# A change to a kernel

A Trainium2 kernel in raw Bass. Each change is traced through the code before it is run; then its result is given, and at the end why.

## The inputs

From the reference program:

~~~python
kernel_name = 'mk_cond_resid_d4_seqx_r2_62f061'
~~~

The reference program's inputs, by name, type and shape:

~~~text
x: float32 [2, 2048, 512]
cond_1024: float32 [2, 512]
L0_cond_Wx: float32 [512, 512]
L0_cond_Wh: float32 [512, 512]
L0_cond_b: float32 [512]
L2_cond_W_ih: float32 [512, 512]
L2_cond_W_hh: float32 [512, 512]
L2_cond_b_ih: float32 [512]
L2_cond_b_hh: float32 [512]
L3_cond_Wz: float32 [1024, 512]
L3_cond_bz: float32 [512]
L3_cond_Wr: float32 [1024, 512]
L3_cond_br: float32 [512]
L3_cond_Wh: float32 [1024, 512]
L3_cond_bh: float32 [512]
L3_cond_Wp: float32 [512, 512]
L3_cond_bp: float32 [512]
~~~

## The kernel

This version passes the check below.

~~~python
import concourse.bass as bass
from concourse import mybir
from contextlib import ExitStack
B, T, D = 2, 2048, 512
P = 128
QUAD = 32
NJ = P // QUAD
KT = D // P
STEPS = QUAD // B
ROWS = STEPS * B
CHUNKS = T // STEPS
PROP = 4
LAG = 2
GROUPS = STEPS // PROP
HALF = STEPS // 2
PARTS = 3
def cond_resid_kernel(nc, xT, condT, w_rnn_x, w_rnn_h, b_rnn, w_ih, w_hh, b_ih, b_hh,
                      w_rc_x, w_z_x, w_r_h, w_z_h, w_c_h, b_rcz, w_p, b_p, rnn_spill, gates_spill, out):
    fp32, bf16 = mybir.dt.float32, mybir.dt.bfloat16
    ALU = mybir.AluOpType
    ACT = mybir.ActivationFunctionType
    ctx = ExitStack()
    with ctx:
        def sb(name, *free, dtype=fp32):
            return ctx.enter_context(nc.sbuf_tensor(name, [P, *free], dtype))[:]
        def sem(name):
            return ctx.enter_context(nc.semaphore(name))
        rnn_x = sb("rnn_x", KT, D)
        rnn_h = sb("rnn_h", KT, NJ, P)
        rnn_h_parts = sb("rnn_h_parts", KT, NJ, PARTS, P, dtype=bf16)
        ih = sb("ih", KT, D)
        hh = sb("hh", KT, D)
        rc_x = sb("rc_x", KT, NJ, 2 * P)
        z_x = sb("z_x", KT, D)
        r_h = sb("r_h", KT, D)
        z_h = sb("z_h", KT, D)
        c_h = sb("c_h", KT, D)
        prop_w = sb("prop_w", KT, D)
        bias_ih = sb("bias_ih", KT)
        bias_hh = sb("bias_hh", KT)
        bias_rnn = sb("bias_rnn", P)
        bias_rcz = sb("bias_rcz", 3, P)
        bias_p = sb("bias_p", P)
        zeros = sb("zeros", QUAD)
        cond = sb("cond", KT, B)
        ones = sb("ones", QUAD)
        x_next = sb("x_next", KT, ROWS)
        x_mid = sb("x_mid", KT, ROWS)
        rnn_hist = sb("rnn_hist", KT, ROWS)
        rnn_rows = sb("rnn_rows", P)
        gates_rows = sb("gates_rows", 3, P)
        rnn_seeds = sb("rnn_seeds", STEPS, PARTS, P)
        gates_seeds = sb("gates_seeds", STEPS, 3, P)
        x1 = sb("x1", KT, ROWS)
        qx = sb("qx", KT, ROWS)
        qx_half = sb("qx_half", 2, ROWS)
        qx_sum = sb("qx_sum", ROWS)
        logit = sb("logit", ROWS)
        top = sb("top", STEPS)
        shifted = sb("shifted", ROWS)
        expd = sb("expd", ROWS)
        denom = sb("denom", STEPS)
        inv = sb("inv", STEPS)
        weight = sb("weight", ROWS)
        weight1 = sb("weight1", ROWS)
        x2 = sb("x2", KT, ROWS)
        mid_T = sb("mid_T", KT, ROWS)
        mid_pre = sb("mid_pre", KT, ROWS)
        mid_tanh = sb("mid_tanh", KT, ROWS)
        x3_new = sb("x3_new", KT, ROWS)
        x3 = sb("x3", KT, ROWS)
        y = sb("y", KT, ROWS)
        h_term = sb("h_term", KT, B)
        h_term_a = sb("h_term_a", KT, B)
        h_term_T = sb("h_term_T", KT, QUAD)
        l_parts = sb("l_parts", KT, PARTS, B, dtype=bf16)
        l_rest = sb("l_rest", KT, B)
        l_T = sb("l_T", PARTS * P)
        l_pre = sb("l_pre", KT, B)
        r_tanh, z_tanh = sb("r_tanh", KT, B), sb("z_tanh", KT, B)
        h_half = sb("h_half", KT, B)
        rh = sb("rh", KT, B)
        one_less_z = sb("one_less_z", KT, B)
        h_prop = sb("h_prop", KT, B)
        scan_mul = sb("scan_mul", KT, B, 2)
        scan_add = sb("scan_add", KT, B, 2)
        gru_hist = sb("gru_hist", STEPS, KT, B, 2)
        def bank(name):
            return ctx.enter_context(nc.psum_tensor(name, [P, 512], fp32))
        ps_r, ps_z, ps_c, ps_l, ps_p, ps_logit, ps_mid, ps_proj = (
            bank(n) for n in ("ps_r", "ps_z", "ps_c", "ps_l", "ps_p", "ps_logit", "ps_mid", "ps_proj"))
        r_T, z_T, c_T, p_T = (ps[:, P:2 * P].rearrange("p (k r) -> p k r", k=KT) for ps in (ps_r, ps_z, ps_c, ps_p))
        loaded_rnn, loaded_ih, loaded_gru = sem("loaded_rnn"), sem("loaded_ih"), sem("loaded_gru")
        x_next_loaded, x_mid_loaded, stored = sem("x_next_loaded"), sem("x_mid_loaded"), sem("stored")
        banks_clear, banks_open, ones_set, states_set = sem("banks_clear"), sem("banks_open"), sem("ones_set"), sem("states_set")
        h_term_product, h_term_T_done = sem("h_term_product"), sem("h_term_T_done")
        h_term_a_done, h_term_ready = sem("h_term_a_done"), sem("h_term_ready")
        l_seeded, l_product, l_T_done, l_pre_done, l_tanh_done = (
            sem(n) for n in ("l_seeded", "l_product", "l_T_done", "l_pre_done", "l_tanh_done"))
        l_high_done, l_rest_done, l_middle_done, l_ready = (sem(n) for n in ("l_high_done", "l_rest_done", "l_middle_done", "l_ready"))
        weight_parts = sem("weight_parts")
        r_seeded, r_product, r_T_done, r_tanh_done = (sem(n) for n in ("r_seeded", "r_product", "r_T_done", "r_tanh_done"))
        z_seeded, z_product, z_T_done, z_tanh_done = (sem(n) for n in ("z_seeded", "z_product", "z_T_done", "z_tanh_done"))
        c_seeded, c_product, c_T_done, c_tanh_done = (sem(n) for n in ("c_seeded", "c_product", "c_T_done", "c_tanh_done"))
        h_half_done, rh_ready, z_done, one_less_z_done, kept_done, h_ready = (
            sem(n) for n in ("h_half_done", "rh_ready", "z_done", "one_less_z_done", "kept_done", "h_ready"))
        p_seeded, p_product, p_T_done, p_ready = (sem(n) for n in ("p_seeded", "p_product", "p_T_done", "p_ready"))
        x1_done, qx_done, qx_half_done, qx_sum_done = (sem(n) for n in ("x1_done", "qx_done", "qx_half_done", "qx_sum_done"))
        logit_product, logit_done, top_done, shifted_done = (sem(n) for n in ("logit_product", "logit_done", "top_done", "shifted_done"))
        expd_done, denom_done, inv_done, weight_done = (sem(n) for n in ("expd_done", "denom_done", "inv_done", "weight_done"))
        weight1_done, x2_done, mid_product, mid_T_done = (sem(n) for n in ("weight1_done", "x2_done", "mid_product", "mid_T_done"))
        mid_pre_done, mid_tanh_done, x3_new_done, rc_in_product = (sem(n) for n in ("mid_pre_done", "mid_tanh_done", "x3_new_done", "rc_in_product"))
        rc_rows_done, z_in_product, z_rows_done = (sem(n) for n in ("rc_rows_done", "z_in_product", "z_rows_done"))
        rnn_in_product, rnn_rows_done = sem("rnn_in_product"), sem("rnn_rows_done")
        rnn_spilled, gates_spilled, seeds_clear = sem("rnn_spilled"), sem("gates_spilled"), sem("seeds_clear")
        rnn_fetched = [sem("rnn_fetched_0"), sem("rnn_fetched_1")]
        gates_fetched = [sem("gates_fetched_0"), sem("gates_fetched_1")]
        y_ready, x3_ready = sem("y_ready"), sem("x3_ready")
        def after(engine, semaphore, count):
            if not isinstance(count, int) or count > 0:
                engine.wait_ge(semaphore, count)
        def parts(i):
            if not isinstance(i, int):
                return True, True, True, True
            return i < CHUNKS, 1 <= i <= CHUNKS, LAG <= i, i + 2 < CHUNKS
        def next_rnn(i):
            return not isinstance(i, int) or i + 1 < CHUNKS
        def next_gru(i):
            return not isinstance(i, int) or LAG <= i + 1 < CHUNKS + LAG
        def last_step(i, u):
            return isinstance(i, int) and i == CHUNKS + LAG - 1 and u == STEPS - 1
        def all_iterations(engine, iteration):
            for i in range(LAG + 1):
                iteration(i)
            with engine.Fori(LAG + 1, CHUNKS - 2) as i:
                iteration(i)
            for i in range(CHUNKS - 2, CHUNKS + LAG):
                iteration(i)
        block = ctx.enter_context(nc.Block())
        @block.sync
        def _(sp):
            sp.dma_start(x_next[:, :, :], xT[0, :, :, :]).then_inc(x_next_loaded, 16)
            for tile, dram in ((rnn_x, w_rnn_x), (bias_rnn, b_rnn), (cond, condT), (rnn_h.rearrange("p k j n -> p k (j n)"), w_rnn_h)):
                sp.dma_start(tile, dram).then_inc(loaded_rnn, 16)
            sp.dma_start(x_mid[:, :, :], xT[0, :, :, :]).then_inc(x_mid_loaded, 16)
            for tile, dram in ((hh, w_hh), (bias_ih, b_ih), (bias_hh, b_hh), (ih, w_ih)):
                sp.dma_start(tile, dram).then_inc(loaded_ih, 16)
            def spill_rnn(chunk):
                sp.wait_ge(rnn_rows_done, chunk + 1)
                for half in range(2):
                    after(sp, rnn_fetched[half], 16 * B * chunk)
                sp.dma_start(rnn_spill, rnn_rows[:, :]).then_inc(rnn_spilled, 16)
            def fetch_rnn(chunk, half):
                steps = slice(HALF * half, HALF * (half + 1))
                sp.wait_ge(rnn_spilled, 16 * (chunk + 1))
                after(sp, l_seeded, STEPS * chunk - STEPS + HALF * (half + 1))
                for b in range(B):
                    sp.dma_start(rnn_seeds[b:P:QUAD, steps, 0, :], rnn_spill.rearrange("(j t b) n -> j t b n", j=NJ, b=B)[:, steps, b, :])\
                      .then_inc(rnn_fetched[half], 16)
            def fetch_gates(chunk, half):
                steps = slice(HALF * half, HALF * (half + 1))
                sp.wait_ge(gates_spilled, 16 * (chunk + 1))
                for seeded in (r_seeded, z_seeded, c_seeded):
                    after(sp, seeded, STEPS * chunk - STEPS + HALF * (half + 1))
                for b in range(B):
                    sp.dma_start(gates_seeds[b:P:QUAD, steps, :, :],
                                 gates_spill.rearrange("(j t b) g n -> j t b g n", j=NJ, b=B)[:, steps, b, :, :])\
                      .then_inc(gates_fetched[half], 16)
            sp.wait_ge(rnn_in_product, 1)
            sp.dma_start(x_next[:, :, :], xT[1, :, :, :]).then_inc(x_next_loaded, 16)
            sp.wait_ge(seeds_clear, 3)
            spill_rnn(0)
            fetch_rnn(0, 0)
            fetch_rnn(0, 1)
            for tile, dram in ((rc_x, w_rc_x), (z_x, w_z_x), (bias_rcz, b_rcz), (bias_p, b_p), (r_h, w_r_h), (z_h, w_z_h),
                               (c_h, w_c_h), (prop_w, w_p)):
                sp.dma_start(tile, dram).then_inc(loaded_gru, 16)
            def iteration(i):
                rnn, mid, gru, proj = parts(i)
                if proj:
                    sp.wait_ge(rnn_in_product, i + 2)
                    sp.dma_start(x_next[:, :, :], xT[i + 2, :, :, :]).then_inc(x_next_loaded, 16)
                if mid and (not isinstance(i, int) or i < CHUNKS):
                    sp.wait_ge(x1_done, i)
                    sp.dma_start(x_mid[:, :, :], xT[i, :, :, :]).then_inc(x_mid_loaded, 16)
                if next_rnn(i):
                    spill_rnn(i + 1)
                    fetch_rnn(i + 1, 0)
                if mid:
                    sp.wait_ge(rc_rows_done, i)
                    sp.wait_ge(z_rows_done, i)
                    for half in range(2):
                        after(sp, gates_fetched[half], 16 * B * (i - 1))
                    sp.dma_start(gates_spill, gates_rows[:, :, :]).then_inc(gates_spilled, 16)
                    fetch_gates(i - 1, 0)
                    fetch_gates(i - 1, 1)
                if next_rnn(i):
                    fetch_rnn(i + 1, 1)
                if gru:
                    sp.wait_ge(y_ready, i - LAG + 1)
                    sp.dma_start(out[i - LAG, :, :, :], y[:, :, :]).then_inc(stored, 16)
            all_iterations(sp, iteration)
            sp.wait_ge(stored, 16 * CHUNKS)
        @block.gpsimd
        def _(pool):
            tt = nc.gpsimd.tensor_tensor
            nc.gpsimd.memset(ones[:, :], 1.0).then_inc(ones_set, 1)
            nc.gpsimd.memset(rnn_seeds[:, :, :, :], 0.0).then_inc(seeds_clear, 1)
            nc.gpsimd.memset(gates_seeds[:, :, :, :], 0.0).then_inc(seeds_clear, 1)
            nc.gpsimd.memset(zeros[:, :], 0.0).then_inc(seeds_clear, 1)
            pool.wait_ge(loaded_rnn, 16 * 4)
            pool.wait_ge(loaded_ih, 16 * 4)
            pool.wait_ge(h_term_T_done, 1)
            tt(h_term_a[:, :, :], h_term_T[:, :, 0:B], bias_hh[:, :].unsqueeze(2).to_broadcast([P, KT, B]), ALU.add).then_inc(h_term_a_done, 1)
            pool.wait_ge(h_term_a_done, 1)
            tt(h_term[:, :, :], h_term_a[:, :, :], bias_ih[:, :].unsqueeze(2).to_broadcast([P, KT, B]), ALU.add).then_inc(h_term_ready, 1)
            pool.wait_ge(h_term_ready, 1)
            def by_time(tile):
                return tile.rearrange("p k (t b) -> p k t b", b=B)
            def iteration(i):
                rnn, mid, gru, proj = parts(i)
                if mid:
                    pool.wait_ge(l_tanh_done, STEPS * i)
                    pool.wait_ge(x_mid_loaded, 16 * i)
                    tt(x1[:, :, :], x_mid[:, :, :], rnn_hist[:, :, :], ALU.add).then_inc(x1_done, 1)
                    pool.wait_ge(x1_done, i)
                    for k in range(KT):
                        last = tt(qx[:, k, :].rearrange("p (t b) -> p t b", b=B), x1[:, k, :].rearrange("p (t b) -> p t b", b=B),
                                  cond[:, k, :].unsqueeze(1).to_broadcast([P, STEPS, B]), ALU.mult)
                    last.then_inc(qx_done, 1)
                    pool.wait_ge(qx_done, i)
                    tt(qx_half[:, :, :], qx[:, 0:2, :], qx[:, 2:4, :], ALU.add).then_inc(qx_half_done, 1)
                    pool.wait_ge(qx_half_done, i)
                    tt(qx_sum[:, :], qx_half[:, 0, :], qx_half[:, 1, :], ALU.add).then_inc(qx_sum_done, 1)
                    pool.wait_ge(top_done, i)
                    pair = logit[:, :].rearrange("p (t b) -> p t b", b=B)
                    tt(shifted[:, :].rearrange("p (t b) -> p t b", b=B), pair, top[:, :].unsqueeze(2).to_broadcast([P, STEPS, B]),
                       ALU.subtract).then_inc(shifted_done, 1)
                    pool.wait_ge(expd_done, i)
                    epair = expd[:, :].rearrange("p (t b) -> p t b", b=B)
                    tt(denom[:, :], epair[:, :, 0], epair[:, :, 1], ALU.add).then_inc(denom_done, 1)
                    pool.wait_ge(inv_done, i)
                    tt(weight[:, :].rearrange("p (t b) -> p t b", b=B), epair, inv[:, :].unsqueeze(2).to_broadcast([P, STEPS, B]),
                       ALU.mult).then_inc(weight_done, 1)
                    pool.wait_ge(weight_done, i)
                    tt(weight1[:, :], weight[:, :], ones[:, :], ALU.add).then_inc(weight1_done, 1)
                    pool.wait_ge(weight1_done, i)
                    tt(x2[:, :, :], x1[:, :, :], weight1[:, :].unsqueeze(1).to_broadcast([P, KT, ROWS]), ALU.mult).then_inc(x2_done, 1)
                    pool.wait_ge(mid_T_done, i)
                    for k in range(KT):
                        last = tt(mid_pre[:, k, :].rearrange("p (t b) -> p t b", b=B), mid_T[:, k, :].rearrange("p (t b) -> p t b", b=B),
                                  h_term[:, k, :].unsqueeze(1).to_broadcast([P, STEPS, B]), ALU.add)
                    last.then_inc(mid_pre_done, 1)
                    pool.wait_ge(mid_tanh_done, i)
                    tt(x3_new[:, :, :], x2[:, :, :], mid_tanh[:, :, :], ALU.add).then_inc(x3_new_done, 1)
                if gru:
                    pool.wait_ge(h_ready, STEPS * (i - LAG + 1))
                    after(pool, stored, 16 * (i - LAG))
                    for k in range(KT):
                        last = tt(y[:, k, :].rearrange("p (t b) -> p t b", b=B), x3[:, k, :].rearrange("p (t b) -> p t b", b=B),
                                  gru_hist[:, :, k, :, 1], ALU.add)
                    last.then_inc(y_ready, 1)
                    pool.wait_ge(y_ready, i - LAG + 1)
                if mid:
                    tt(x3[:, :, :], x2[:, :, :], mid_tanh[:, :, :], ALU.add).then_inc(x3_ready, 1)
                    pool.wait_ge(x3_ready, i)
            all_iterations(pool, iteration)
        @block.tensor
        def _(pe):
            def product(psum, rows, stationary, weights, width=P, tiles=range(KT)):
                for k in tiles:
                    for j in range(NJ):
                        last = nc.tensor.matmul(psum[QUAD * j:QUAD * j + rows, 0:width], stationary(k), weights(k, j),
                                                start=(k == 0), stop=(k == KT - 1))
                return last
            def seeded_product(psum, stationary, w):
                for k in range(KT):
                    for j in range(NJ):
                        last = nc.tensor.matmul(psum[QUAD * j:QUAD * j + B, 0:P], stationary(k), w[:, k, P * j:P * (j + 1)],
                                                start=False, stop=(k == KT - 1), skip_group_check=True)
                return last
            def rnn_product():
                for k in range(KT):
                    for j in range(NJ):
                        last = nc.tensor.matmul(ps_l[QUAD * j:QUAD * j + PARTS * B, 0:PARTS * P],
                                                l_parts[:, k, :, :].rearrange("p q b -> p (q b)"),
                                                rnn_h_parts[:, k, j, :, :].rearrange("p q n -> p (q n)"),
                                                start=False, stop=(k == KT - 1), skip_group_check=True)
                return last
            def open_bank(psum, width=P):
                for j in range(NJ):
                    last = nc.tensor.matmul(psum[QUAD * j:QUAD * (j + 1), 0:width], zeros[:, :], rnn_x[:, 0, 0:width], start=True, stop=True)
                return last
            def columns(w):
                return lambda k, j: w[:, k, P * j:P * (j + 1)]
            def project_rnn_input(chunk, tiles=range(KT)):
                if tiles[0] == 0:
                    pe.wait_ge(x_next_loaded, 16 * (chunk + 1))
                    after(pe, rnn_rows_done, chunk)
                last = product(ps_proj, ROWS, lambda k: x_next[:, k, :], columns(rnn_x), tiles=tiles)
                if tiles[-1] == KT - 1:
                    last.then_inc(rnn_in_product, 1)
            pe.wait_ge(banks_clear, 1)
            pe.wait_ge(loaded_rnn, 16 * 4)
            project_rnn_input(0)
            pe.wait_ge(seeds_clear, 3)
            open_bank(ps_l, PARTS * P).then_inc(banks_open, 1)
            for psum in (ps_p, ps_r, ps_z, ps_c):
                open_bank(psum).then_inc(banks_open, 1)
            project_rnn_input(1)
            pe.wait_ge(loaded_ih, 16 * 4)
            product(ps_mid, B, lambda k: cond[:, k, :], columns(hh)).then_inc(h_term_product, 1)
            pe.wait_ge(states_set, 2)
            pe.wait_ge(weight_parts, 2 * PARTS - 1)
            pe.wait_ge(ones_set, 1)
            MID = {3: (0, 1, 2), 4: (3,)}
            RC_IN = {7: (0, 1), 11: (2, 3)}
            Z_IN = {8: (0,), 9: (1,), 10: (2,), 12: (3,)}
            RNN_IN = {13: (0,), 14: (1,), 15: (2, 3)}
            def iteration(i):
                rnn, mid, gru, proj = parts(i)
                if isinstance(i, int) and i == 1:
                    pe.wait_ge(loaded_gru, 16 * 8)
                for u in range(STEPS):
                    t_rnn = STEPS * i + u
                    t_gru = STEPS * (i - LAG) + u
                    props = GROUPS * (i - LAG) + u // PROP
                    if gru:
                        if u % PROP == 0:
                            pe.wait_ge(p_ready, props)
                            state = lambda k: h_prop[:, k, :]
                        else:
                            pe.wait_ge(h_ready, t_gru)
                            state = lambda k: gru_hist[:, u - 1, k, :, 1]
                        pe.wait_ge(r_seeded, t_gru + 1)
                        seeded_product(ps_r, state, r_h).then_inc(r_product, 1)
                        pe.wait_ge(z_seeded, t_gru + 1)
                        seeded_product(ps_z, state, z_h).then_inc(z_product, 1)
                        pe.wait_ge(c_seeded, t_gru + 1)
                        pe.wait_ge(rh_ready, t_gru + 1)
                        seeded_product(ps_c, lambda k: rh[:, k, :], c_h).then_inc(c_product, 1)
                    if rnn:
                        after(pe, l_ready, t_rnn)
                        pe.wait_ge(l_seeded, t_rnn + 1)
                        rnn_product().then_inc(l_product, 1)
                    if mid and u == 1:
                        pe.wait_ge(qx_sum_done, i)
                        for j in range(NJ):
                            last = nc.tensor.matmul(ps_logit[QUAD * j:QUAD * (j + 1), 0:ROWS], ones[:, :], qx_sum[:, :], start=True, stop=True)
                        last.then_inc(logit_product, 1)
                    if u % PROP == PROP - 1:
                        if gru and not last_step(i, u):
                            pe.wait_ge(h_ready, t_gru + 1)
                            pe.wait_ge(p_seeded, props + 1)
                            seeded_product(ps_p, lambda k: gru_hist[:, u, k, :, 1], prop_w).then_inc(p_product, 1)
                    if mid and u in MID:
                        if 0 in MID[u]:
                            pe.wait_ge(x2_done, i)
                        last = product(ps_mid, ROWS, lambda k: x2[:, k, :], columns(ih), tiles=MID[u])
                        if KT - 1 in MID[u]:
                            last.then_inc(mid_product, 1)
                    if mid and u in RC_IN:
                        if 0 in RC_IN[u]:
                            pe.wait_ge(x3_new_done, i)
                        last = product(ps_mid, ROWS, lambda k: x3_new[:, k, :], lambda k, j: rc_x[:, k, j, :], 2 * P, RC_IN[u])
                        if KT - 1 in RC_IN[u]:
                            last.then_inc(rc_in_product, 1)
                    if mid and u in Z_IN:
                        if 0 in Z_IN[u]:
                            pe.wait_ge(rnn_rows_done, i + 2 if not isinstance(i, int) else min(i + 2, CHUNKS))
                        last = product(ps_proj, ROWS, lambda k: x3_new[:, k, :], columns(z_x), tiles=Z_IN[u])
                        if KT - 1 in Z_IN[u]:
                            last.then_inc(z_in_product, 1)
                    if proj and u in RNN_IN:
                        if 0 in RNN_IN[u] and mid:
                            pe.wait_ge(z_rows_done, i)
                        project_rnn_input(i + 2, RNN_IN[u])
            all_iterations(pe, iteration)
        @block.vector
        def _(dve):
            tt = nc.vector.tensor_tensor
            for psum in (ps_r, ps_z, ps_c, ps_l, ps_p, ps_logit, ps_mid, ps_proj):
                last = nc.vector.memset(psum[:, :], 0.0)
            last.then_inc(banks_clear, 1)
            nc.vector.memset(scan_mul[:, :, :, :], 0.0).then_inc(banks_clear, 1)
            dve.wait_ge(banks_clear, 2)
            def transposed(tile, psum):
                return nc.vector.transpose(tile, psum[:, 0:P])
            def flat(tile):
                return tile.rearrange("p k r -> p (k r)")
            def rnn_input_rows(chunk):
                dve.wait_ge(rnn_in_product, chunk + 1)
                after(dve, rnn_spilled, 16 * chunk)
                tt(rnn_rows[:, :], ps_proj[:, 0:P], bias_rnn[:, :], ALU.add).then_inc(rnn_rows_done, 1)
            dve.wait_ge(loaded_rnn, 16 * 4)
            rnn_input_rows(0)
            nc.vector.tensor_copy(h_prop[:, :, :], cond[:, :, :]).then_inc(states_set, 1)
            nc.vector.tensor_copy(l_parts[:, :, 0, :], cond[:, :, :]).then_inc(l_high_done, 1)
            dve.wait_ge(l_high_done, 1)
            tt(l_rest[:, :, :], cond[:, :, :], l_parts[:, :, 0, :], ALU.subtract).then_inc(l_rest_done, 1)
            dve.wait_ge(l_rest_done, 1)
            nc.vector.tensor_copy(l_parts[:, :, 1, :], l_rest[:, :, :]).then_inc(l_middle_done, 1)
            dve.wait_ge(l_middle_done, 1)
            tt(l_parts[:, :, 2, :], l_rest[:, :, :], l_parts[:, :, 1, :], ALU.subtract).then_inc(states_set, 1)
            for part in range(PARTS):
                nc.vector.tensor_copy(rnn_h_parts[:, :, :, part, :], rnn_h[:, :, :, :]).then_inc(weight_parts, 1)
                if part < PARTS - 1:
                    dve.wait_ge(weight_parts, 2 * part + 1)
                    tt(rnn_h[:, :, :, :], rnn_h[:, :, :, :], rnn_h_parts[:, :, :, part, :], ALU.subtract).then_inc(weight_parts, 1)
                    dve.wait_ge(weight_parts, 2 * part + 2)
            dve.wait_ge(h_term_product, 1)
            transposed(flat(h_term_T[:, :, :]), ps_mid).then_inc(h_term_T_done, 1)
            rnn_input_rows(1)
            dve.wait_ge(states_set, 2)
            def rnn_T(i, u):
                dve.wait_ge(l_product, STEPS * i + u + 1)
                nc.vector.transpose(l_T[:, :], ps_l[:, 0:PARTS * P]).then_inc(l_T_done, 1)
                dve.wait_ge(l_T_done, STEPS * i + u + 1)
                nc.vector.tensor_reduce(l_pre[:, :, :], l_T.rearrange("p (w k r) -> p k r w", w=PARTS, k=KT)[:, :, 0:PARTS * B, :]
                                        .rearrange("p k (q b) w -> p k b w q", b=B), mybir.AxisListType.XY, ALU.add).then_inc(l_pre_done, 1)
            def rnn_rest(i, u):
                t = STEPS * i + u + 2
                dve.wait_ge(l_tanh_done, t - 1)
                dve.wait_ge(l_high_done, t)
                tt(l_rest[:, :, :], rnn_hist[:, :, B * u:B * (u + 1)], l_parts[:, :, 0, :], ALU.subtract).then_inc(l_rest_done, 1)
            def rnn_middle(i, u):
                dve.wait_ge(l_rest_done, STEPS * i + u + 2)
                nc.vector.tensor_copy(l_parts[:, :, 1, :], l_rest[:, :, :]).then_inc(l_middle_done, 1)
            def rnn_low(i, u):
                dve.wait_ge(l_middle_done, STEPS * i + u + 2)
                tt(l_parts[:, :, 2, :], l_rest[:, :, :], l_parts[:, :, 1, :], ALU.subtract).then_inc(l_ready, 1)
            def iteration(i):
                rnn, mid, gru, proj = parts(i)
                for u in range(STEPS):
                    t = STEPS * (i - LAG) + u
                    props = GROUPS * (i - LAG) + u // PROP
                    if gru:
                        if u % PROP == 0:
                            after(dve, p_ready, props)
                            state = h_prop[:, :, :]
                        else:
                            dve.wait_ge(h_ready, t)
                            state = gru_hist[:, u - 1, :, :, 1]
                        nc.vector.tensor_scalar(h_half[:, :, :], state, 0.5, None, ALU.mult).then_inc(h_half_done, 1)
                    if rnn and u % PROP:
                        rnn_T(i, u - 1)
                        if not gru:
                            rnn_rest(i, u - 1)
                            rnn_middle(i, u - 1)
                            rnn_low(i, u - 1)
                    if mid and u == 5:
                        dve.wait_ge(mid_product, i)
                        transposed(flat(mid_T[:, :, :]), ps_mid).then_inc(mid_T_done, 1)
                    if mid and u == 12:
                        dve.wait_ge(rc_in_product, i)
                        if isinstance(i, int) and i == 1:
                            dve.wait_ge(loaded_gru, 16 * 8)
                        after(dve, gates_spilled, 16 * (i - 1))
                        tt(gates_rows[:, 0:2, :].rearrange("p g n -> p (g n)"), ps_mid[:, 0:2 * P],
                           bias_rcz[:, 0:2, :].rearrange("p g n -> p (g n)"), ALU.add).then_inc(rc_rows_done, 1)
                    if mid and u == 13:
                        dve.wait_ge(z_in_product, i)
                        tt(gates_rows[:, 2, :], ps_proj[:, 0:P], bias_rcz[:, 2, :], ALU.add).then_inc(z_rows_done, 1)
                    if mid and u == 2:
                        dve.wait_ge(logit_product, i)
                        nc.vector.tensor_scalar(logit[:, :], ps_logit[:, 0:ROWS], float(D) ** -0.5, None, ALU.mult).then_inc(logit_done, 1)
                        dve.wait_ge(logit_done, i)
                        pair = logit[:, :].rearrange("p (t b) -> p t b", b=B)
                        tt(top[:, :], pair[:, :, 0], pair[:, :, 1], ALU.max).then_inc(top_done, 1)
                    if mid and u == 3:
                        dve.wait_ge(denom_done, i)
                        nc.vector.reciprocal(inv[:, :], denom[:, :]).then_inc(inv_done, 1)
                    if gru:
                        if rnn and u % PROP:
                            rnn_rest(i, u - 1)
                        dve.wait_ge(r_product, t + 1)
                        transposed(ps_r[:, P:2 * P], ps_r).then_inc(r_T_done, 1)
                        if rnn and u % PROP:
                            rnn_middle(i, u - 1)
                        dve.wait_ge(h_half_done, t + 1)
                        dve.wait_ge(r_tanh_done, t + 1)
                        nc.vector.scalar_tensor_tensor(rh[:, :, :], r_tanh[:, :, :], 1.0, h_half[:, :, :], ALU.add, ALU.mult).then_inc(rh_ready, 1)
                        if rnn and u % PROP:
                            rnn_low(i, u - 1)
                        dve.wait_ge(z_product, t + 1)
                        transposed(ps_z[:, P:2 * P], ps_z).then_inc(z_T_done, 1)
                        dve.wait_ge(z_tanh_done, t + 1)
                        nc.vector.tensor_scalar(one_less_z[:, :, :], z_tanh[:, :, :], -0.5, 0.5, ALU.mult, ALU.add).then_inc(one_less_z_done, 1)
                        nc.vector.tensor_scalar(scan_mul[:, :, :, 1], z_tanh[:, :, :], 0.5, 0.5, ALU.mult, ALU.add).then_inc(z_done, 1)
                        dve.wait_ge(one_less_z_done, t + 1)
                        tt(scan_add[:, :, :, 1], one_less_z[:, :, :], state, ALU.mult).then_inc(kept_done, 1)
                        dve.wait_ge(c_product, t + 1)
                        transposed(ps_c[:, P:2 * P], ps_c).then_inc(c_T_done, 1)
                        dve.wait_ge(z_done, t + 1)
                        dve.wait_ge(kept_done, t + 1)
                        if u == 0:
                            after(dve, y_ready, i - LAG)
                        dve.wait_ge(c_tanh_done, t + 1)
                        nc.vector.tensor_tensor_scan(gru_hist[:, u, :, :, :].rearrange("p k b s -> p (k b s)"),
                                                     scan_mul[:, :, :, :].rearrange("p k b s -> p (k b s)"),
                                                     scan_add[:, :, :, :].rearrange("p k b s -> p (k b s)"),
                                                     0.0, ALU.mult, ALU.add).then_inc(h_ready, 1)
                    if u % PROP == PROP - 1:
                        if rnn:
                            rnn_T(i, u)
                        if gru and not last_step(i, u):
                            dve.wait_ge(p_product, props + 1)
                            transposed(ps_p[:, P:2 * P], ps_p).then_inc(p_T_done, 1)
                        if rnn:
                            rnn_rest(i, u)
                            rnn_middle(i, u)
                            rnn_low(i, u)
                        if proj and u == STEPS - 1:
                            rnn_input_rows(i + 2)
            all_iterations(dve, iteration)
        @block.scalar
        def _(act):
            def seed(psum, rows, width=P):
                return nc.scalar.activation(psum[:, 0:width], rows, ACT.Copy)
            def seed_rnn(i, u):
                if u % HALF == 0:
                    act.wait_ge(rnn_fetched[u // HALF], 16 * B * (i + 1))
                after(act, l_T_done, STEPS * i + u)
                seed(ps_l, rnn_seeds[:, u, :, :].rearrange("p q n -> p (q n)"), PARTS * P).then_inc(l_seeded, 1)
            def seed_gate(i, u, gate, psum, T_done, seeded):
                if u % HALF == 0:
                    act.wait_ge(gates_fetched[u // HALF], 16 * B * (i - LAG + 1))
                after(act, T_done, STEPS * (i - LAG) + u)
                seed(psum, gates_seeds[:, u, gate, :]).then_inc(seeded, 1)
            def seed_next_gate(i, u, gate, psum, T_done, seeded):
                if u < STEPS - 1:
                    seed_gate(i, u + 1, gate, psum, T_done, seeded)
                elif next_gru(i):
                    seed_gate(i + 1, 0, gate, psum, T_done, seeded)
            def rnn_tanh(i, u):
                act.wait_ge(l_pre_done, STEPS * i + u + 1)
                if u == 0 and not (isinstance(i, int) and i == 0):
                    act.wait_ge(x1_done, i)
                nc.scalar.activation(rnn_hist[:, :, B * u:B * (u + 1)], l_pre[:, :, :], ACT.Tanh).then_inc(l_tanh_done, 1)
                nc.scalar.activation(l_parts[:, :, 0, :], l_pre[:, :, :], ACT.Tanh).then_inc(l_high_done, 1)
                if u < STEPS - 1:
                    seed_rnn(i, u + 1)
                elif next_rnn(i):
                    seed_rnn(i + 1, 0)
            act.wait_ge(banks_open, 5)
            act.wait_ge(states_set, 2)
            seed_rnn(0, 0)
            def iteration(i):
                rnn, mid, gru, proj = parts(i)
                for u in range(STEPS):
                    t = STEPS * (i - LAG) + u
                    props = GROUPS * (i - LAG) + u // PROP
                    if rnn and u % PROP:
                        rnn_tanh(i, u - 1)
                    if mid and u == 6:
                        act.wait_ge(mid_pre_done, i)
                        nc.scalar.activation(mid_tanh[:, :, :], mid_pre[:, :, :], ACT.Tanh).then_inc(mid_tanh_done, 1)
                    if gru:
                        act.wait_ge(r_T_done, t + 1)
                        nc.scalar.activation(r_tanh[:, :, :], r_T[:, :, 0:B], ACT.Tanh, scale=0.5).then_inc(r_tanh_done, 1)
                        seed_next_gate(i, u, 0, ps_r, r_T_done, r_seeded)
                        act.wait_ge(z_T_done, t + 1)
                        nc.scalar.activation(z_tanh[:, :, :], z_T[:, :, 0:B], ACT.Tanh, scale=0.5).then_inc(z_tanh_done, 1)
                        seed_next_gate(i, u, 2, ps_z, z_T_done, z_seeded)
                        act.wait_ge(c_T_done, t + 1)
                        nc.scalar.activation(scan_add[:, :, :, 0], c_T[:, :, 0:B], ACT.Tanh).then_inc(c_tanh_done, 1)
                        seed_next_gate(i, u, 1, ps_c, c_T_done, c_seeded)
                    if mid and u == 2:
                        act.wait_ge(shifted_done, i)
                        nc.scalar.activation(expd[:, :], shifted[:, :], ACT.Exp).then_inc(expd_done, 1)
                    if u % PROP == PROP - 1:
                        if rnn:
                            rnn_tanh(i, u)
                        if gru and not last_step(i, u):
                            act.wait_ge(p_T_done, props + 1)
                            nc.scalar.activation(h_prop[:, :, :], p_T[:, :, 0:B], ACT.Tanh).then_inc(p_ready, 1)
                            seed(ps_p, bias_p[:, :]).then_inc(p_seeded, 1)
                if isinstance(i, int) and i == LAG - 1:
                    act.wait_ge(loaded_gru, 16 * 8)
                    seed(ps_p, bias_p[:, :]).then_inc(p_seeded, 1)
                    for gate, psum, T_done, seeded in ((0, ps_r, r_T_done, r_seeded), (2, ps_z, z_T_done, z_seeded),
                                                       (1, ps_c, c_T_done, c_seeded)):
                        seed_gate(i + 1, 0, gate, psum, T_done, seeded)
            all_iterations(act, iteration)
def kernel(**inputs):
    import numpy as np
    import concourse.bacc as bacc
    from concourse.bass_utils import run_bass_kernel_spmd
    a = {k: np.asarray(v) for k, v in inputs.items()}
    def by_feature(w):
        rest = w.shape[1:]
        w = w.reshape(NJ, KT, QUAD, *rest)
        return np.ascontiguousarray(np.swapaxes(w, 1, 2).reshape(P, KT, *rest))
    def by_row(b):
        return np.ascontiguousarray(np.repeat(b.reshape(NJ, P), QUAD, axis=0))
    Wr, Wz, Wh = a["L3_cond_Wr"], a["L3_cond_Wz"], a["L3_cond_Wh"]
    rc = np.stack([Wr[:D].reshape(D, NJ, P), Wh[:D].reshape(D, NJ, P)], axis=2).reshape(D, NJ, 2 * P)
    x = a["x"].reshape(B, CHUNKS, STEPS, NJ, KT, QUAD).transpose(1, 3, 5, 4, 2, 0)
    x = np.ascontiguousarray(x.reshape(CHUNKS, P, KT, ROWS))
    arrays = {
        "xT": x, "condT": by_feature(a["cond_1024"].T),
        "w_rnn_x": by_feature(a["L0_cond_Wx"]), "w_rnn_h": by_feature(a["L0_cond_Wh"]), "b_rnn": by_row(a["L0_cond_b"]),
        "w_ih": by_feature(a["L2_cond_W_ih"].T), "w_hh": by_feature(a["L2_cond_W_hh"].T),
        "b_ih": by_feature(a["L2_cond_b_ih"]), "b_hh": by_feature(a["L2_cond_b_hh"]),
        "w_rc_x": by_feature(rc), "w_z_x": by_feature(Wz[:D]),
        "w_r_h": by_feature(Wr[D:]), "w_z_h": by_feature(Wz[D:]), "w_c_h": by_feature(Wh[D:]),
        "b_rcz": np.stack([by_row(a["L3_cond_" + n]) for n in ("br", "bh", "bz")], axis=1),
        "w_p": by_feature(a["L3_cond_Wp"]), "b_p": by_row(a["L3_cond_bp"]),
    }
    nc = bacc.Bacc("TRN2", target_bir_lowering=False, num_devices=1)
    args = [nc.dram_tensor(name, v.shape, mybir.dt.from_np(v.dtype), kind="ExternalInput").ap() for name, v in arrays.items()]
    args.append(nc.dram_tensor("rnn_spill", (P, P), mybir.dt.float32, kind="Internal").ap())
    args.append(nc.dram_tensor("gates_spill", (P, 3, P), mybir.dt.float32, kind="Internal").ap())
    args.append(nc.dram_tensor("y_out", (CHUNKS, P, KT, ROWS), mybir.dt.float32, kind="ExternalOutput").ap())
    cond_resid_kernel(nc, *args)
    got = run_bass_kernel_spmd(nc, [arrays], core_ids=[0]).results[0]["y_out"]
    got = got.reshape(CHUNKS, NJ, QUAD, KT, STEPS, B).transpose(5, 0, 4, 1, 3, 2)
    return np.ascontiguousarray(got.reshape(B, T, D))
~~~

## The check

Each version is built for the chip and then run in the instruction-level simulator with its race detector on. The run must end, and the outputs must be finite and agree with the reference within bounds. A version can fail by a data race, a semaphore race, a deadlock, NaN or inf, wrong values, a read of memory that it has not written, or a refusal by the build. The simulator fills memory that was never written with NaN and refuses most reads of bytes that still belong to an earlier tile.

## Change 1, to the kernel above

~~~diff
--- before.py
+++ after.py
@@ -13,6 +13,7 @@
 LAG = 2
 GROUPS = STEPS // PROP
 HALF = STEPS // 2
+FRONT = 2
 PARTS = 3
 def cond_resid_kernel(nc, xT, condT, w_rnn_x, w_rnn_h, b_rnn, w_ih, w_hh, b_ih, b_hh,
                       w_rc_x, w_z_x, w_r_h, w_z_h, w_c_h, b_rcz, w_p, b_p, rnn_spill, gates_spill, out):
@@ -89,7 +90,10 @@
             return ctx.enter_context(nc.psum_tensor(name, [P, 512], fp32))
         ps_r, ps_z, ps_c, ps_l, ps_p, ps_logit, ps_mid, ps_proj = (
             bank(n) for n in ("ps_r", "ps_z", "ps_c", "ps_l", "ps_p", "ps_logit", "ps_mid", "ps_proj"))
-        r_T, z_T, c_T, p_T = (ps[:, P:2 * P].rearrange("p (k r) -> p k r", k=KT) for ps in (ps_r, ps_z, ps_c, ps_p))
+        z_T = ps_z[:, P:2 * P].rearrange("p (k r) -> p k r", k=KT)
+        r_T, c_T, p_T = ([bank[:, P:2 * P].rearrange("p (k r) -> p k r", k=KT)[:, k, :] for bank, k in
+                          ((front, slice(0, FRONT)), (others, slice(FRONT, KT)))]
+                         for front, others in ((ps_p, ps_r), (ps_p, ps_c), (ps_r, ps_p)))
         loaded_rnn, loaded_ih, loaded_gru = sem("loaded_rnn"), sem("loaded_ih"), sem("loaded_gru")
         x_next_loaded, x_mid_loaded, stored = sem("x_next_loaded"), sem("x_mid_loaded"), sem("stored")
         banks_clear, banks_open, ones_set, states_set = sem("banks_clear"), sem("banks_open"), sem("ones_set"), sem("states_set")
@@ -129,6 +133,8 @@
             return not isinstance(i, int) or LAG <= i + 1 < CHUNKS + LAG
         def last_step(i, u):
             return isinstance(i, int) and i == CHUNKS + LAG - 1 and u == STEPS - 1
+        def first_step(i, u):
+            return isinstance(i, int) and i == LAG and u == 0
         def all_iterations(engine, iteration):
             for i in range(LAG + 1):
                 iteration(i)
@@ -136,6 +142,7 @@
                 iteration(i)
             for i in range(CHUNKS - 2, CHUNKS + LAG):
                 iteration(i)
+        PIECES = [(slice(0, FRONT), slice(0, QUAD * FRONT)), (slice(FRONT, KT), slice(QUAD * FRONT, P))]
         block = ctx.enter_context(nc.Block())
         @block.sync
         def _(sp):
@@ -254,7 +261,7 @@
                     pool.wait_ge(mid_tanh_done, i)
                     tt(x3_new[:, :, :], x2[:, :, :], mid_tanh[:, :, :], ALU.add).then_inc(x3_new_done, 1)
                 if gru:
-                    pool.wait_ge(h_ready, STEPS * (i - LAG + 1))
+                    pool.wait_ge(h_ready, 2 * STEPS * (i - LAG + 1))
                     after(pool, stored, 16 * (i - LAG))
                     for k in range(KT):
                         last = tt(y[:, k, :].rearrange("p (t b) -> p t b", b=B), x3[:, k, :].rearrange("p (t b) -> p t b", b=B),
@@ -273,8 +280,10 @@
                         last = nc.tensor.matmul(psum[QUAD * j:QUAD * j + rows, 0:width], stationary(k), weights(k, j),
                                                 start=(k == 0), stop=(k == KT - 1))
                 return last
-            def seeded_product(psum, stationary, w):
+            def seeded_product(psum, stationary, w, ready=None, count=None):
                 for k in range(KT):
+                    if ready is not None and k in (0, FRONT):
+                        pe.wait_ge(ready, count if k == 0 else count + 1)
                     for j in range(NJ):
                         last = nc.tensor.matmul(psum[QUAD * j:QUAD * j + B, 0:P], stationary(k), w[:, k, P * j:P * (j + 1)],
                                                 start=False, stop=(k == KT - 1), skip_group_check=True)
@@ -327,18 +336,17 @@
                     props = GROUPS * (i - LAG) + u // PROP
                     if gru:
                         if u % PROP == 0:
-                            pe.wait_ge(p_ready, props)
+                            ready, count = (p_ready, 2 * props - 1) if not first_step(i, u) else (None, None)
                             state = lambda k: h_prop[:, k, :]
                         else:
-                            pe.wait_ge(h_ready, t_gru)
+                            ready, count = h_ready, 2 * t_gru - 1
                             state = lambda k: gru_hist[:, u - 1, k, :, 1]
                         pe.wait_ge(r_seeded, t_gru + 1)
-                        seeded_product(ps_r, state, r_h).then_inc(r_product, 1)
+                        seeded_product(ps_r, state, r_h, ready, count).then_inc(r_product, 1)
                         pe.wait_ge(z_seeded, t_gru + 1)
                         seeded_product(ps_z, state, z_h).then_inc(z_product, 1)
                         pe.wait_ge(c_seeded, t_gru + 1)
-                        pe.wait_ge(rh_ready, t_gru + 1)
-                        seeded_product(ps_c, lambda k: rh[:, k, :], c_h).then_inc(c_product, 1)
+                        seeded_product(ps_c, lambda k: rh[:, k, :], c_h, rh_ready, 2 * t_gru + 1).then_inc(c_product, 1)
                     if rnn:
                         after(pe, l_ready, t_rnn)
                         pe.wait_ge(l_seeded, t_rnn + 1)
@@ -350,9 +358,8 @@
                         last.then_inc(logit_product, 1)
                     if u % PROP == PROP - 1:
                         if gru and not last_step(i, u):
-                            pe.wait_ge(h_ready, t_gru + 1)
                             pe.wait_ge(p_seeded, props + 1)
-                            seeded_product(ps_p, lambda k: gru_hist[:, u, k, :, 1], prop_w).then_inc(p_product, 1)
+                            seeded_product(ps_p, lambda k: gru_hist[:, u, k, :, 1], prop_w, h_ready, 2 * t_gru + 1).then_inc(p_product, 1)
                     if mid and u in MID:
                         if 0 in MID[u]:
                             pe.wait_ge(x2_done, i)
@@ -386,6 +393,9 @@
             dve.wait_ge(banks_clear, 2)
             def transposed(tile, psum):
                 return nc.vector.transpose(tile, psum[:, 0:P])
+            def pieces_transposed(pieces, psum, T_done):
+                for (_, columns), piece in zip(PIECES, pieces):
+                    nc.vector.transpose(piece.rearrange("p k r -> p (k r)"), psum[:, columns]).then_inc(T_done, 1)
             def flat(tile):
                 return tile.rearrange("p k r -> p (k r)")
             def rnn_input_rows(chunk):
@@ -436,10 +446,10 @@
                     props = GROUPS * (i - LAG) + u // PROP
                     if gru:
                         if u % PROP == 0:
-                            after(dve, p_ready, props)
+                            after(dve, p_ready, 2 * props)
                             state = h_prop[:, :, :]
                         else:
-                            dve.wait_ge(h_ready, t)
+                            dve.wait_ge(h_ready, 2 * t)
                             state = gru_hist[:, u - 1, :, :, 1]
                         nc.vector.tensor_scalar(h_half[:, :, :], state, 0.5, None, ALU.mult).then_inc(h_half_done, 1)
                     if rnn and u % PROP:
@@ -471,15 +481,15 @@
                         dve.wait_ge(denom_done, i)
                         nc.vector.reciprocal(inv[:, :], denom[:, :]).then_inc(inv_done, 1)
                     if gru:
+                        dve.wait_ge(r_product, t + 1)
+                        pieces_transposed(r_T, ps_r, r_T_done)
                         if rnn and u % PROP:
                             rnn_rest(i, u - 1)
-                        dve.wait_ge(r_product, t + 1)
-                        transposed(ps_r[:, P:2 * P], ps_r).then_inc(r_T_done, 1)
-                        if rnn and u % PROP:
                             rnn_middle(i, u - 1)
                         dve.wait_ge(h_half_done, t + 1)
-                        dve.wait_ge(r_tanh_done, t + 1)
-                        nc.vector.scalar_tensor_tensor(rh[:, :, :], r_tanh[:, :, :], 1.0, h_half[:, :, :], ALU.add, ALU.mult).then_inc(rh_ready, 1)
+                        for n, (k, _) in enumerate(PIECES):
+                            dve.wait_ge(r_tanh_done, 2 * t + n + 1)
+                            nc.vector.scalar_tensor_tensor(rh[:, k, :], r_tanh[:, k, :], 1.0, h_half[:, k, :], ALU.add, ALU.mult).then_inc(rh_ready, 1)
                         if rnn and u % PROP:
                             rnn_low(i, u - 1)
                         dve.wait_ge(z_product, t + 1)
@@ -490,22 +500,23 @@
                         dve.wait_ge(one_less_z_done, t + 1)
                         tt(scan_add[:, :, :, 1], one_less_z[:, :, :], state, ALU.mult).then_inc(kept_done, 1)
                         dve.wait_ge(c_product, t + 1)
-                        transposed(ps_c[:, P:2 * P], ps_c).then_inc(c_T_done, 1)
+                        pieces_transposed(c_T, ps_c, c_T_done)
                         dve.wait_ge(z_done, t + 1)
                         dve.wait_ge(kept_done, t + 1)
                         if u == 0:
                             after(dve, y_ready, i - LAG)
-                        dve.wait_ge(c_tanh_done, t + 1)
-                        nc.vector.tensor_tensor_scan(gru_hist[:, u, :, :, :].rearrange("p k b s -> p (k b s)"),
-                                                     scan_mul[:, :, :, :].rearrange("p k b s -> p (k b s)"),
-                                                     scan_add[:, :, :, :].rearrange("p k b s -> p (k b s)"),
-                                                     0.0, ALU.mult, ALU.add).then_inc(h_ready, 1)
+                        for n, (k, _) in enumerate(PIECES):
+                            dve.wait_ge(c_tanh_done, 2 * t + n + 1)
+                            nc.vector.tensor_tensor_scan(gru_hist[:, u, k, :, :].rearrange("p k b s -> p (k b s)"),
+                                                         scan_mul[:, k, :, :].rearrange("p k b s -> p (k b s)"),
+                                                         scan_add[:, k, :, :].rearrange("p k b s -> p (k b s)"),
+                                                         0.0, ALU.mult, ALU.add).then_inc(h_ready, 1)
                     if u % PROP == PROP - 1:
                         if rnn:
                             rnn_T(i, u)
                         if gru and not last_step(i, u):
                             dve.wait_ge(p_product, props + 1)
-                            transposed(ps_p[:, P:2 * P], ps_p).then_inc(p_T_done, 1)
+                            pieces_transposed(p_T, ps_p, p_T_done)
                         if rnn:
                             rnn_rest(i, u)
                             rnn_middle(i, u)
@@ -525,7 +536,7 @@
             def seed_gate(i, u, gate, psum, T_done, seeded):
                 if u % HALF == 0:
                     act.wait_ge(gates_fetched[u // HALF], 16 * B * (i - LAG + 1))
-                after(act, T_done, STEPS * (i - LAG) + u)
+                after(act, T_done, (1 if gate == 2 else 2) * (STEPS * (i - LAG) + u))
                 seed(psum, gates_seeds[:, u, gate, :]).then_inc(seeded, 1)
             def seed_next_gate(i, u, gate, psum, T_done, seeded):
                 if u < STEPS - 1:
@@ -556,14 +567,16 @@
                         act.wait_ge(mid_pre_done, i)
                         nc.scalar.activation(mid_tanh[:, :, :], mid_pre[:, :, :], ACT.Tanh).then_inc(mid_tanh_done, 1)
                     if gru:
-                        act.wait_ge(r_T_done, t + 1)
-                        nc.scalar.activation(r_tanh[:, :, :], r_T[:, :, 0:B], ACT.Tanh, scale=0.5).then_inc(r_tanh_done, 1)
+                        for n, (k, _) in enumerate(PIECES):
+                            act.wait_ge(r_T_done, 2 * t + n + 1)
+                            nc.scalar.activation(r_tanh[:, k, :], r_T[n][:, :, 0:B], ACT.Tanh, scale=0.5).then_inc(r_tanh_done, 1)
                         seed_next_gate(i, u, 0, ps_r, r_T_done, r_seeded)
                         act.wait_ge(z_T_done, t + 1)
                         nc.scalar.activation(z_tanh[:, :, :], z_T[:, :, 0:B], ACT.Tanh, scale=0.5).then_inc(z_tanh_done, 1)
                         seed_next_gate(i, u, 2, ps_z, z_T_done, z_seeded)
-                        act.wait_ge(c_T_done, t + 1)
-                        nc.scalar.activation(scan_add[:, :, :, 0], c_T[:, :, 0:B], ACT.Tanh).then_inc(c_tanh_done, 1)
+                        for n, (k, _) in enumerate(PIECES):
+                            act.wait_ge(c_T_done, 2 * t + n + 1)
+                            nc.scalar.activation(scan_add[:, k, :, 0], c_T[n][:, :, 0:B], ACT.Tanh).then_inc(c_tanh_done, 1)
                         seed_next_gate(i, u, 1, ps_c, c_T_done, c_seeded)
                     if mid and u == 2:
                         act.wait_ge(shifted_done, i)
@@ -572,8 +585,9 @@
                         if rnn:
                             rnn_tanh(i, u)
                         if gru and not last_step(i, u):
-                            act.wait_ge(p_T_done, props + 1)
-                            nc.scalar.activation(h_prop[:, :, :], p_T[:, :, 0:B], ACT.Tanh).then_inc(p_ready, 1)
+                            for n, (k, _) in enumerate(PIECES):
+                                act.wait_ge(p_T_done, 2 * props + n + 1)
+                                nc.scalar.activation(h_prop[:, k, :], p_T[n][:, :, 0:B], ACT.Tanh).then_inc(p_ready, 1)
                             seed(ps_p, bias_p[:, :]).then_inc(p_seeded, 1)
                 if isinstance(i, int) and i == LAG - 1:
                     act.wait_ge(loaded_gru, 16 * 8)
~~~

### Trace

1. The diff, hunk by hunk.
- `FRONT = 2`; `first_step(i, u)`; `PIECES` = (k 0:2, columns 0:64), (k 2:4, columns 64:128).
- `r_T` becomes [`ps_p`, `ps_r`], `c_T` [`ps_p`, `ps_c`], `p_T` [`ps_r`, `ps_p`]. Piece 0 lands at columns 128:192 of the first bank, piece 1 at 192:256 of the second. `z_T` is unchanged.
- Pool: the `h_ready` wait is doubled.
- PE: `seeded_product` waits at k=0 and k=2. The standalone waits on `p_ready`, `h_ready` and `rh_ready` move into it.
- DVE: `pieces_transposed`; doubled state waits; r transposes move ahead of `rnn_rest`; `rh` and the scan are split in two.
- ACT: the `seed_gate` count is doubled except for gate 2; the r, c and p tanh are split in two.

2. Layout. The DVE transpose works in 32×32 blocks (the Trainium skill, "VectorE: DVE Perf Modes"), so source columns 0:64 yield k=0,1 and 64:128 yield k=2,3. `[:, k, :]` merged as `p (k r)` is 64 contiguous fp32 columns, matching `psum[:, columns]`. ACT reads `r_T[n][:, :, 0:B]`, shape [128,2,2], into `r_tanh[:, k, :]`, also [128,2,2]. Each DVE transpose has one PSUM input and an fp32 PSUM output. Seeds and matmuls touch only 0:128, so the pieces never overlap them in bytes.

The scan alternates s=0 (mul 0 from the memset, add tanh c) and s=1. The state resets at every pair, so a split on k changes no value. In the comprehension `bank` and `k` are local and do not disturb `def bank`. The second clause `((front, ...), (others, ...))` is the inner comprehension's first iterable and is evaluated where `front` is bound.

3. Counts. `r_T_done`, `r_tanh_done`, `rh_ready`, `c_T_done`, `c_tanh_done`, `h_ready`, `p_T_done` and `p_ready` now rise by 2 per step or group.
- t=0 (i=2, u=0): `first_step` gives no PE wait; `h_prop` is covered by `states_set` 2. DVE `after(dve, p_ready, 0)` is skipped. c product waits `rh_ready` 1, then 2.
- t=1: PE waits `h_ready` 1, then 2; DVE waits 2.
- t=3: p product waits `h_ready` 7, then 8. ACT waits `p_T_done` 1, 2.
- t=4: props=1; PE waits `p_ready` 1, 2; DVE waits 2.
- i=3, u=0: props=4, t=16; PE waits 7, 8, after four groups have given 8.
- Last step, t=2047: `h_ready` ends at 4096, and Pool waits 2·16·128 = 4096.
- `seed_gate` for step t waits 2t on r and c, both transposes of step t−1; at i=2, u=0 the count is 0 and is skipped.

Each of these semaphores has one incrementing engine. The Trainium skill ("PSUM — Partial Sum Buffer") gives ScalarE and VectorE strict FIFO queues and matmuls that complete in program order, so each count names one instruction. The z product reads the full state after the k=2 wait has already passed on PE.

4. Can two engines now meet in one bank? The same page states that any two of PE, ACT and DVE on one bank and quadrant collide, even at disjoint columns and even read against read. All these accesses span every quadrant.

r, step t: T0 reads `ps_r` 0:64 and writes `ps_p`; T1 reads `ps_r` 64:128 and writes `ps_r`. ACT tanh0 reads `ps_p` after `r_T_done` 2t+1, alongside T1, which touches only `ps_r`. tanh1 and the seed touch `ps_r` after 2t+2. The c and p pairs have the same shape: (`ps_p` | `ps_c`) and (`ps_r` | `ps_p`). Inside a pair the banks stay apart.

5. `ps_p` as the front bank.
- r T0(t) against ACT c tanh0(t−1): DVE passed `c_tanh_done` 2t before scan(t−1).
- c T0(t) against r tanh0(t): DVE passed `r_tanh_done` 2t+2 before `rh`.
- PE p product at u=3: it waits `h_ready` 2t+1. Scan piece 0 waited `c_tanh_done` 2t+1, the last ACT read of `ps_p`, which follows c T0. Closed by `dve.wait_ge(c_tanh_done, 2 * t + n + 1)`.
- Seed of `ps_p` after p tanh, against r T0(t+1). At t=3 ACT issues seed r(4) early, after the r tanh, well before `seed(ps_p, bias_p)`. r T0(4) waits `r_product` 5 and `p_ready` 2. Both follow p tanh1, and neither follows the seed. `p_seeded` is waited on only by PE before the p product at t=7, and DVE has no wait on it.

6. Step 5's last item, followed. ACT: tanh0 (`p_ready` 1), tanh1 (`p_ready` 2), `seed(ps_p, bias_p[:, :]).then_inc(p_seeded, 1)` writing `ps_p` 0:128. PE: after `p_ready` 2, eight matmuls, then `r_product` 5. DVE at u=4: `h_half`; `rnn_T` is skipped since `u % PROP` is 0; `dve.wait_ge(r_product, t + 1)`; T0 writes `ps_p` 128:192.

Does any DVE wait before that point imply the seed? The tail of u=3 has `rnn_rest` waiting on `l_tanh_done` and `l_high_done`, from `rnn_tanh(i, u)`, which ACT issues before the p tanh. `rnn_input_rows` waits on PE and SP only. `rnn_product` at u=3 precedes all of it. So an ACT write and a DVE write to bank `ps_p` have no semaphore path between them. In the passing code the first non-ACT access to `ps_p` after that seed was the p product behind `p_seeded`, so this pair is new. In time the seed is likely to finish first, since eight fp32 matmuls lie between, but timing is not an order.

The first seed, at the end of i=1, is followed on ACT by seed r(0), whose `r_seeded` gates `r_product` 1. FIFO closes that instance, so the first exposed one is i=2, u=3→4.

7. `ps_r` as the front bank for p.
- p T0 writes `ps_r` 128:192 at t=3. ACT seed r(4) writes `ps_r` 0:128 earlier and precedes the c tanh on ACT, which scan(3) waited for: ordered through ACT FIFO.
- PE r product(4) starts after `p_ready` 1, i.e. after tanh0 has read `ps_r`. p T1 and tanh1 touch only `ps_p`. The r product is clear.
- T0 does not overlap the seeded columns 0:128, and DVE writes leave the written-bits alone.

8. SBUF reuse and the moved `rnn_rest`. `h_prop` piece 0 is overwritten after `p_T_done`, long after its readers at u=0. `rh` piece 0 at t follows `r_product` t+1, which follows c product(t−1) on PE. `r_tanh` at t follows T0(t), after `rh`(t−1) on DVE. `rnn_rest(i, u−1)` waits on `rnn_tanh(i, u−1)`, which ACT issues before the r tanh and which needs only `l_pre_done` from `rnn_T`, earlier on DVE. No cycle forms.

9. Weighing. Counts, shapes and values hold, and no deadlock appears. The one open pair is `seed(ps_p, ...)` on ACT against r T0 into `ps_p` on DVE: same bank, disjoint columns, unordered from t=4 onward on every group. No printed line closes it. If the detector judges banks by ordering, it reports a PSUM bank conflict. If it judges only bytes or overlap in simulated time, the run passes, because the bytes are disjoint and the seed probably ends first. The Trainium skill does not say which. The forecast is a data race, with a pass as a close second.

Verdict before the run: it fails with a data race (chance of passing: 42 in 100).

### Result

The version failed with a data race.

~~~text
PsumBankConflict: PSUM bank conflict (core 0): DVE WRITE(ps_p) and the earlier Activation WRITE(ps_p) both use PSUM bank 4, partitions 0-31, and nothing orders them: the earlier instruction is Activation instruction #151 and engine DVE is only synchronized with Activation instructions through #150.
Prior Instruction I-12959 : ACT Activation out=[dt.float32@ps_p_set:[[512, 128], [1, 128]]] in=[dt.float32@bias_p_set:[[128, 128], [1, 128]], 0, 1, 0] func=ActivationFunctionType.Copy  update:S[p_seeded]++1
Current Instruction I-9297 : DVE StreamTranspose wait:S[r_product]>=5 out=[dt.float32@ps_p_set+128:[[512, 128], [1, 64]]] in=[dt.float32@ps_r_set:[[512, 128], [1, 64]]]  update:S[r_T_done]++1
~~~

## Trying a fix

Step 6 found this. The earlier ACT write is `seed(ps_p, bias_p[:, :])`, instruction #151, incrementing `p_seeded`; the DVE write is r T0 after `r_product` 5, t=4. DVE knows ACT only through #150, the second p tanh. The repair makes DVE wait for the seed.

~~~diff
--- before.py
+++ after.py
@@ -482,4 +482,6 @@
                         nc.vector.reciprocal(inv[:, :], denom[:, :]).then_inc(inv_done, 1)
                     if gru:
+                        if u % PROP == 0:
+                            dve.wait_ge(p_seeded, props + 1)
                         dve.wait_ge(r_product, t + 1)
                         pieces_transposed(r_T, ps_r, r_T_done)
~~~

`p_seeded` is 1 from the seed at i=1 and gains 1 per group, so `props + 1` names the seed of the group just ended: 2 at t=4. That seed directly follows the second p tanh on ACT, whose `p_ready` DVE has already waited for, so no cycle forms. Later ACT accesses to `ps_p` are ordered by `r_tanh_done`, `c_tanh_done` and `p_ready`, and the next seed by this same wait. The other front-bank pairs recount as ordered; a hidden conflict in one of them is the remaining risk, and a small one. Chance of passing: 90 in 100.

The patched version passed the check.

The run confirms that the added wait orders the seed and r T0 and that no other conflict lay behind them; the patched version was not run on a chip. The patch cures the fault and keeps the split. It gives up only the freedom of r T0 to overtake the seed at `u % PROP == 0`. At i=2, u=0 the wait adds no order, since `r_seeded` and `r_product` already supply it.

## Why change 1 failed

The hazard behind the case is in the Trainium skill, "PSUM — Partial Sum Buffer": two engines that use one bank and quadrant at the same time collide even at disjoint columns; what decides the run is that the detector reports two engines' accesses to one bank and quadrant when nothing orders them, as its message says. In the original kernel, after the opening memset, DVE wrote `ps_p` only after `p_product`, which PE issued behind `pe.wait_ge(p_seeded, props + 1)`.

On a chip, if the two writes overlap, that page reports a collision error and mostly dropped writes; whether they overlap in time is not run.

The trace in hindsight. Steps 5 and 6 decided it, and their path holds. Step 6's count "after `p_ready` 2, eight matmuls" holds, since k=2,3 × NJ=4 gives 8. Step 8 is inexact where it says that `rnn_tanh` needs only `l_pre_done`: at its `u == 0` it also waits on `x1_done` from Pool for i above 0, which does not bear on the failure. Step 9's open doubt, whether the detector judges by bank ordering or by bytes and timing, is settled: columns 0:128 and 128:192 are disjoint, and it still reported an unordered pair. The stated chance of a pass was too high given step 4's rule. The trace named no second fault, and the patched version showed none.

To carry over. When a change moves an engine's PSUM output into a bank and quadrant that another engine also reads or writes, list every access of the other engines there and find an order against each, including a seed issued just after the instruction whose semaphore is waited on; disjoint columns do not exempt the pair.
